# A change to a kernel

A Trainium2 kernel in raw Bass. Each change is traced through the code before it is run; then its result is given, and at the end why.

## The inputs

From the reference program:

~~~python
kernel_name = 'mk_seq_postln_d1_jaxref_r4_9dc92a'
_drawn_inputs = setup_inputs
def setup_inputs(seed: int=0):
    np.random.seed(seed)
    _w = jnp.asarray
    def _L0_attn_setup():
        import jax, jax.numpy as jnp
        import numpy as np
        D_MODEL = 256
        D_STATE = 64
        EXPAND = 2
        D_INNER = D_MODEL * EXPAND
        DT_RANK = 32
        B, L = (4, 1024)
        key = jax.random.key(seed)
        ks = jax.random.split(key, 8)
        s = lambda fan_in: 1.0 / np.sqrt(fan_in)
        return {'x': jax.random.normal(ks[0], (B, L, D_MODEL), dtype=jnp.float32), 'W_in': jax.random.uniform(ks[1], (2 * D_INNER, D_MODEL), minval=-s(D_MODEL), maxval=s(D_MODEL)), 'conv_w': jax.random.uniform(ks[2], (D_INNER, 1, 4), minval=-s(4), maxval=s(4)), 'conv_b': jax.random.uniform(ks[3], (D_INNER,), minval=-s(4), maxval=s(4)), 'W_x': jax.random.uniform(ks[4], (DT_RANK + 2 * D_STATE, D_INNER), minval=-s(D_INNER), maxval=s(D_INNER)), 'W_dt': jax.random.uniform(ks[5], (D_INNER, DT_RANK), minval=-s(DT_RANK), maxval=s(DT_RANK)), 'b_dt': jax.random.uniform(ks[6], (D_INNER,), minval=-s(DT_RANK), maxval=s(DT_RANK)), 'W_out': jax.random.uniform(ks[7], (D_MODEL, D_INNER), minval=-s(D_INNER), maxval=s(D_INNER))}
    _L0_attn_in = _L0_attn_setup()
    def _L0_ffn_setup():
        import jax, jax.numpy as jnp
        import numpy as np
        E = 16
        K = 4
        NG = 4
        TG = 2
        SCALE = 2.5
        NORM_TOPK = True
        H = 256
        I = 128
        SH_I = I * 2
        B, S = (2, 512)
        key = jax.random.key(seed)
        ks = jax.random.split(key, 9)
        def w(k, shape, fan_in):
            return jax.random.normal(k, shape, jnp.float32) * (1.0 / np.sqrt(fan_in))
        return {'hidden_states': jax.random.normal(ks[0], (B, S, H), jnp.float32), 'gate_w': w(ks[1], (E, H), H), 'gate_bias': jnp.zeros((E,), jnp.float32), 'Wg': w(ks[2], (E, I, H), H), 'Wu': w(ks[3], (E, I, H), H), 'Wd': w(ks[4], (E, H, I), I), 'Ws_g': w(ks[5], (SH_I, H), H), 'Ws_u': w(ks[6], (SH_I, H), H), 'Ws_d': w(ks[7], (H, SH_I), SH_I)}
    _L0_ffn_in = _L0_ffn_setup()
    _d = {'L0_attn_x': _L0_attn_in['x'], 'L0_attn_W_in': _L0_attn_in['W_in'], 'L0_attn_conv_w': _L0_attn_in['conv_w'], 'L0_attn_conv_b': _L0_attn_in['conv_b'], 'L0_attn_W_x': _L0_attn_in['W_x'], 'L0_attn_W_dt': _L0_attn_in['W_dt'], 'L0_attn_b_dt': _L0_attn_in['b_dt'], 'L0_attn_W_out': _L0_attn_in['W_out'], 'L0_ffn_gate_w': _L0_ffn_in['gate_w'], 'L0_ffn_gate_bias': _L0_ffn_in['gate_bias'], 'L0_ffn_Wg': _L0_ffn_in['Wg'], 'L0_ffn_Wu': _L0_ffn_in['Wu'], 'L0_ffn_Wd': _L0_ffn_in['Wd'], 'L0_ffn_Ws_g': _L0_ffn_in['Ws_g'], 'L0_ffn_Ws_u': _L0_ffn_in['Ws_u'], 'L0_ffn_Ws_d': _L0_ffn_in['Ws_d']}
    _x0 = _d['L0_attn_x']
    _d['L0_attn_x'] = jax.random.normal(jax.random.fold_in(jax.random.key(seed), 1), (2, 2048, 256), dtype=_x0.dtype)
    del _x0
    return _d
def setup_inputs(seed=0):
    import zlib
    import numpy as np
    out = dict(_drawn_inputs(seed))
    spreads = {'L0_ffn_gate_bias': (0.0, 0.1)}
    factors = {'L0_attn_W_x': 6.592, 'L0_attn_W_dt': 6.322, 'L0_attn_b_dt': 5.03}
    for name, (base, spread) in spreads.items():
        noise = np.random.default_rng([zlib.crc32(name.encode()), seed]).standard_normal(out[name].shape)
        drawn = base * np.exp(spread * noise) if base else spread * noise
        out[name] = jnp.asarray(drawn.astype(out[name].dtype))
    for name, factor in factors.items():
        out[name] = (out[name] * factor).astype(out[name].dtype)
    return out
~~~

## The kernel

This version passes the check below. Parts that the changes do not touch are left out, as marked.

~~~python
import concourse.bass as bass
from concourse import mybir
from contextlib import ExitStack
P = 128
F32 = mybir.dt.float32
F32R = mybir.dt.float32r
BF16 = mybir.dt.bfloat16
I32 = mybir.dt.int32
ALU = mybir.AluOpType
ACT = mybir.ActivationFunctionType
AX_X = mybir.AxisListType.X
EPS = 1e-5
SCALE = 2.5
TOP = 4
# ... lines 15 to 18 left out
EXP_MAX = 2.0 ** 60
def mamba_moe(nc, x_tok, x_T, w_in_T, conv_w, conv_b, w_x_T, w_dt_T, b_dt, w_out_T,
              gate_w_T, gate_bias, wg_T, wu_T, wd_T, ws_g_T, ws_u_T, ws_d_T, out, seq_len):
    N, D = x_tok.shape
    DI = w_in_T.shape[1] // 2
    R = w_dt_T.shape[0]
    TAPS = conv_w.shape[2]
    E, _, I = wg_T.shape
    SH = ws_d_T.shape[0]
    T = 512
    NT = N // T
    SUB = T // P
    KD, KI, KS = D // P, DI // P, SH // P
    NG = 4
    EG = E // NG
    ROW = D + 2 * E
# ... lines 35 to 40 left out
    HTILES = -(-(N // HALVES * TOP // P + E) // (SUB * RING)) * SUB * RING
    NTILES = HALVES * HTILES
    HALO = TAPS - 1
    x_buf = nc.dram_tensor("x_buf", (HALVES * HALF, ROW), F32).ap()
    y_buf = nc.dram_tensor("y_buf", (TOP * N, D), F32).ap()
    with ExitStack() as ctx:
# ... lines 47 to 50 left out
        psum = ctx.enter_context(nc.psum_tensor("psum", [P, 8, T], F32))
        res = sb("res", [P, N // P, D])
        ident = sb("ident", [P, P])
# ... lines 54 to 65 left out
        row, row_end = sb("row", [P, SUB, ROW]), sb("row_end", [P, SUB, ROW])
# ... lines 67 to 76 left out
        raw_gu = sb("raw_gu", [P, E, KD, 2 * I], F32, p0)
        raw_d = sb("raw_d", [P, E, D], F32, p0)
        p1sb = lambda name, shape, dt=F32: sb(name, shape, dt, p0)
# ... lines 80 to 105 stand in the diff
        ones = p1sb("ones", [P, P], BF16)
        before = p1sb("before", [P, NG, NG])
        tok_row = p1sb("tok_row", [P, SUB])
        sg = p1sb("sg", [P, KS, T])
        sh = p1sb("sh", [P, KS, T])
# ... lines 111 to 125 left out
        pos8 = top8
# ... lines 127 to 132 stand in the diff
        t_hi, t_lo = ([p2sb(f"{n}{i}", [P, KD, T], F32R) for i in range(2)] for n in ("t_hi", "t_lo"))
        g_act = p2sb("g_act", [P, SUB, I])
        e_act = p2sb("e_act", [P, SUB, I])
        a_hi, a_lo = p2sb("a_hi", [P, T], F32R), p2sb("a_lo", [P, T], F32R)
        y_out = [p2sb(f"y_out{i}", [P, SUB, D]) for i in range(2)]
        assert 4 * KD * T + 2 * SUB * I + 2 * T + 2 * SUB * D == E * KD * 2 * I
        ew_d_lo = p2sb("ew_d_lo", [P, E, D], F32R)
# ... lines 140 to 159 stand in the diff
            tile_in0 tile_in1 tile_in2 tile_in3 t_mm t_h t_l gu_mm g_silu e_mul at_mm a_h a_l y_mm
# ... lines 161 to 171 left out
        def at_least(eng, name, n):
            if isinstance(n, int) and n <= 0:
                return
            eng.wait_ge(s[name], n)
# ... lines 176 to 179 left out
        NORM_STEPS = 4 + 3 * NEWTON
# ... lines 181 to 189 left out
        def is_first(j, u):
            return isinstance(j, int) and j == 0 and u == 0
        HQ, HB = HTILES // SUB, HTILES // SUB // RING
        NB = HALVES * HB
        HG = HT
# ... lines 195 to 214 left out
        def block_beside(j, u):
            first = isinstance(j, int) and j == NB - HG
# ... lines 217 to 234 left out
        def sum_of(g, i):
            return psum[:, 2 * (g - HG) + i // 2, (i % 2) * D:(i % 2 + 1) * D]
# ... lines 237 to 250 stand in the diff
        def _(sp_):
            sp_.dma_start(win_f, w_in_T.rearrange("(k p) n -> p k n", p=P)).then_inc(s["w_in_in"], 16)
            def load_x(t):
                at_least(sp_, "x_hi_done", t)
                at_least(sp_, "x_lo_done", t)
                sp_.dma_start(xT[:, :, :], x_T.rearrange("(k p) n -> p k n", p=P)[:, :, bass.ds(t * T, T)]) \
                   .then_inc(s["xT_in"], 16)
            def load_tok(t):
                at_least(sp_, "ln_in", 2 * t)
                sp_.dma_start(xtok, x_tok.rearrange("(n p) d -> p n d", p=P)[:, bass.ds(t * SUB, SUB), :]) \
                   .then_inc(s["xtok_in"], 16)
# ... lines 262 to 273 stand in the diff
            for i, w in enumerate((ws_g_T, ws_u_T)):
                sp_.dma_start(wsgu_f[:, :, i * SH:(i + 1) * SH],
                              w.rearrange("(k p) n -> p k n", p=P)).then_inc(s["w_sgu_in"], 16)
            sp_.dma_start(wsd[:, :, :], ws_d_T.rearrange("(k p) n -> p k n", p=P)).then_inc(s["w_sd_in"], 16)
# ... lines 278 to 303 left out
            at_least(sp_, "table_done", 2)
# ... lines 305 to 311 stand in the diff
                              [:, bass.ds(SUB * g + i, 1), :, :].squeeze(1)).then_inc(s[f"y_in{u}"], 16)
            def load_tiles(j, u):
                q, slot, turn, _ = quad(j, u)
# ... lines 315 to 320 stand in the diff
                       .then_inc(s[f"tile_in{slot}"], 16)
# ... lines 322 to 337 left out
        def _(pool):
# ... lines 339 to 357 left out
            nc.gpsimd.iota(tile_no[:, :], pattern=[[0, 1]], base=0, channel_multiplier=1,
# ... lines 359 to 382 stand in the diff
                at_least_alone(pool, "routed", t + 1)
                at_least_alone(pool, "row_x", t + 1)
                for b in range(SUB):
                    for k in range(TOP):
                        nc.gpsimd.indirect_dma_start(
                            out=x_buf, out_offset=bass.IndirectOffsetOnAxis(ap=row_id[:, b, k:k + 1], axis=0),
                            in_=row[:, b, :], in_offset=None).then_inc(s["sent"], 16)
            x_low(0)
# ... lines 391 to 397 stand in the diff
                if not first:
# ... lines 399 to 401 left out
                tile(t)
# ... lines 403 to 409 stand in the diff
                                        ALU.subtract).then_inc(s["ew_gu_low"], 1)
# ... lines 411 to 431 left out
        def split_mm(pe, o, w_hi, w_lo, v_hi, v_lo, start, stop):
            pe.matmul(o, w_hi, v_hi, start=start, stop=False)
            pe.matmul(o, w_hi, v_lo, start=False, stop=False)
# ... lines 435 to 456 stand in the diff
                at_least(pe, "x1T_h", t)
                at_least(pe, "x1T_l", t)
# ... lines 459 to 467 stand in the diff
                    o = psum[:, 4 + b // 2, (b % 2) * D:(b % 2 + 1) * D]
                    for c in range(KI):
                        mm = pe.matmul(o, m[:, c, b * P:(b + 1) * P], wout[:, c, :], start=c == 0, stop=c == KI - 1)
                    if b % 2:
                        mm.then_inc(s["wout_mm"], 1)
            def transposes(t):
                for b in range(SUB):
                    at_least(pe, "x1_done", SUB * t + b + 1)
                    for k in range(KD):
                        mm = pe.transpose(psum[:, 4 + k, b * P:(b + 1) * P], x1[:, b, k * P:(k + 1) * P], ident[:, :])
                mm.then_inc(s["xt_mm"], 1)
            def gate(t):
# ... lines 480 to 482 left out
                for b in range(SUB):
                    r = slice(b * P, (b + 1) * P)
                    for k in range(KD):
                        o = psum[:, 3, b * 2 * E:(b + 1) * 2 * E]
                        pe.matmul(o, x1T_hi[:, k, r], gw_split[:, k, :], start=k == 0, stop=False)
                        mm = pe.matmul(o, x1T_lo[:, k, r], gw_split[:, k, :], start=False, stop=k == KD - 1)
                mm.then_inc(s["gate_mm"], 1)
            def shared_up(t, i):
                at_least(pe, "res_done", 2 * t)
                at_least(pe, "h_done", KS * t + i)
                for j in range(2):
                    c = slice(j * SH + i * P, j * SH + (i + 1) * P)
                    for k in range(KD):
                        mm = split_mm(pe, psum[:, 6 + j, :], wsgu_hi[:, k, c], wsgu_lo[:, k, c],
                                      x1T_hi[:, k, :], x1T_lo[:, k, :], k == 0, k == KD - 1)
                mm.then_inc(s["sgu_mm"], 1)
            def ranks(t):
# ... lines 500 to 506 left out
                for b in range(SUB):
                    mm = pe.matmul(psum[:, 3, 3 * SUB * E:(3 * SUB + 1) * E], ones[:, :], sel16[:, b, :],
                                   start=b == 0, stop=b == SUB - 1)
                mm.then_inc(s["rank_mm"], 1)
            def shared_down(t):
                at_least(pe, "h_done", KS * (t + 1))
                for b in range(SUB):
                    o = psum[:, 6 + b // 2, (b % 2) * D:(b % 2 + 1) * D]
                    for c in range(KS):
                        mm = pe.matmul(o, sh[:, c, b * P:(b + 1) * P], wsd[:, c, :], start=c == 0, stop=c == KS - 1)
                    if b % 2:
                        mm.then_inc(s["sd_mm"], 1)
            def table_mm(h):
                at_least(pe, "table_step", TABLE_STEPS * (h + 1))
                for i, v in enumerate((tile_ef, tile_row)):
                    mm = pe.matmul(table_bank(h, i), v[:, :], ident[:, 0:HTILES], start=True, stop=True)
                mm.then_inc(s["table_mm"], 1)
# ... lines 524 to 540 stand in the diff
                    ranks(t - 1)
                if not last:
# ... lines 543 to 546 left out
                if not first:
                    shared_down(t - 1)
# ... lines 549 to 559 stand in the diff
            pe.wait_ge(s["gw_l"], 1)
            tile(0, first=True)
            pe.wait_ge(s["tri_ready"], 1)
            pe.wait_ge(s["ones_ready"], 1)
            pe.wait_ge(s["wsgu_h"], 1)
            pe.wait_ge(s["wsgu_l"], 1)
# ... lines 566 to 575 left out
            def turn_x(j, u):
                q, slot, turn, par = quad(j, u)
                at_least(pe, f"tile_in{slot}", 16 * SUB * (turn + 1))
                for k in range(KD):
                    at_least(pe, "t_l", KD * (q - 1) + k + 1)
                    for i in range(SUB):
                        mm = pe.transpose(psum[:, 2 + k, i * P:(i + 1) * P],
# ... lines 583 to 645 left out
            for g in range(HG, HALVES * HG):
                for i, (u, n) in enumerate(slots_of(g)):
                    at_least(pe, "y_paired", SUB * g + i + 1 - len(blocks_behind))
                    terms = (res[:, SUB * g + i, :], y_in[u][:, 0, :], y_in[u][:, 1, :])
                    for k, v in enumerate(terms):
                        mm = pe.matmul(sum_of(g, i), ident[:, :], v, start=k == 0, stop=k == len(terms) - 1)
                    mm.then_inc(s[f"y_used{u}"], 1)
        @block.scalar
        def _(act):
# ... lines 655 to 705 stand in the diff
                at_least(act, "sgu_mm", KS * t)
                A(x1T_hi[:, :, :], psum[:, 4:4 + KD, :], ACT.Copy).then_inc(s["x1T_h"], 1)
            def gate_exp(t):
                at_least(act, "gate_sum", t + 1)
# ... lines 710 to 759 stand in the diff
                    split_x(t + 2)
                if not last:
# ... lines 762 to 764 left out
                if last:
                    copy_row(t, row_end)
                gate_exp(t)
# ... lines 768 to 780 stand in the diff
            act.wait_ge(s["w_sgu_in"], 32)
            A(wsgu_hi[:, :, :], wsgu_f, ACT.Copy).then_inc(s["wsgu_h"], 1)
            act.wait_ge(s["win_l"], 1)
            act.wait_ge(s["wdt_l"], 1)
            act.wait_ge(s["wsgu_l"], 1)
# ... lines 786 to 790 left out
            tile(NT - 2, more=False)
# ... lines 792 to 799 stand in the diff
                q, slot, turn, par = quad(j, u)
                at_least(act, "t_mm", KD * q + k + 1)
                at_least(act, "gu_mm", q - 1)
                A(t_hi[par][:, k, :], psum[:, 2 + k, :], ACT.Copy).then_inc(s["t_h"], 1)
# ... lines 804 to 820 left out
            def out_norm(k):
                first, n = norm_blocks(k)
# ... lines 823 to 849 left out
        def _(dve):
            V = nc.vector
            def f32(ap):
                return ap.bitcast(F32)
            def inverse_root(v, neg_half, half_bits, y, h, name, n):
# ... lines 855 to 859 left out
                V.tensor_scalar(neg_half, v, -0.5, None, ALU.mult).then_inc(s[name], 1)
# ... lines 861 to 863 left out
                for i in range(NEWTON):
                    then(V.tensor_tensor(h, y, y, ALU.mult))
                    then(V.tensor_tensor(h, h, neg_half, ALU.mult))
# ... lines 867 to 903 stand in the diff
                    V.tensor_tensor(m[:, c, :], m[:, c, :], sp[:, c, :], ALU.mult).then_inc(s["y_done"], 1)
# ... lines 905 to 911 stand in the diff
                                           psum[:, 4 + h, :].rearrange("p (b d) -> p b d", d=D),
                                           ALU.mult, ALU.add).then_inc(s["ln_in"], 1)
                for b in range(SUB):
                    at_least(dve, "ln_in", 2 * t + b // 2 + 1)
                    V.bn_stats(stats[:, b, :], x1[:, b, :]).then_inc(s["bn"], 1)
                for b in range(SUB):
                    at_least_alone(dve, "bn", SUB * t + b + 1)
                    V.bn_aggr(mv[:, b, :], stats[:, b, :]).then_inc(s["bn_mv"], 1)
                dve.wait_ge(s["bn_mv"], SUB * (t + 1))
                n = NORM_STEPS * t
                V.tensor_scalar(var[:, :], mv[:, :, 1], EPS, None, ALU.add).then_inc(s["norm_step"], 1)
                dve.wait_ge(s["norm_step"], n + 1)
                inverse_root(var[:, :], neg_half[:, :], half_bits[:, :], rstd[:, :], newton[:, :], "norm_step", n + 1)
                for b in range(SUB):
                    V.tensor_scalar(x1[:, b, :], x1[:, b, :], mv[:, b, 0:1], rstd[:, b:b + 1],
                                    ALU.subtract, ALU.mult).then_inc(s["x1_done"], 1)
            def x1T_low(t):
                at_least(dve, "x1T_h", t + 1)
                V.tensor_tensor(x1T_lo[:, :, :], psum[:, 4:4 + KD, :], f32(x1T_hi[:, :, :]), ALU.subtract) \
# ... lines 931 to 946 stand in the diff
                done[0] += 1
                ins.then_inc(s["route_step"], 1)
# ... lines 949 to 1060 left out
            def tile(t, first=False, last=False, more=True):
                if not last:
# ... lines 1063 to 1084 stand in the diff
                    if last:
# ... lines 1086 to 1091 left out
                if not first:
                    residual(t - 1)
# ... lines 1094 to 1100 stand in the diff
            V.memset(ones_f[:, :, :], 1.0).then_inc(s["pre_zero"], 1)
            V.memset(block_start[:, :, 1:E], 1.0).then_inc(s["pre_zero"], 1)
            V.memset(block_start[:, :, 0:1], 0.0).then_inc(s["pre_zero"], 1)
# ... lines 1104 to 1114 stand in the diff
            dve.wait_ge(s["wsgu_h"], 1)
            V.tensor_tensor(wsgu_lo[:, :, :], wsgu_f, f32(wsgu_hi[:, :, :]), ALU.subtract).then_inc(s["wsgu_l"], 1)
# ... lines 1117 to 1172 left out
            def norm(k):
                first, n = norm_blocks(k)
                steps = NORM_STEPS * k
# ... lines 1176 to 1188 left out
            def iteration(j, u):
# ... lines 1190 to 1192 left out
                if u + 2 < quads_left(j):
# ... lines 1194 to 1200 stand in the diff
                    if u == RING - 1:
# ... lines 1202 to 1266 left out
~~~

## The check

Each version is built for the chip and then run in the instruction-level simulator with its race detector on. The run must end, and the outputs must be finite and agree with the reference within bounds. A version can fail by a data race, a semaphore race, a deadlock, NaN or inf, wrong values, a read of memory that it has not written, or a refusal by the build. The simulator fills memory that was never written with NaN and refuses most reads of bytes that still belong to an earlier tile.

## Change 1, to the kernel above

~~~diff
--- before.py
+++ after.py
@@ -80,26 +80,25 @@
         win_hi, win_lo = (p1sb(n, [P, KD, 2 * DI], F32R) for n in ("win_hi", "win_lo"))
         xT = p1sb("xT", [P, KD, T])
         x_hi, x_lo = (p1sb(n, [P, KD, T], F32R) for n in ("x_hi", "x_lo"))
-        xs = p1sb("xs", [P, KI, HALO + T])
         xc = p1sb("xc", [P, KI, T])
         zs = p1sb("zs", [P, KI, T])
         m = p1sb("m", [P, KI, T])
         sp = p1sb("sp", [P, KI, T])
-        wx = p1sb("wx", [P, KI, 2 * R])
-        wdt_hi = p1sb("wdt_hi", [2 * R, DI], F32R)
-        wdt_lo = p1sb("wdt_lo", [R, DI], F32R)
+        KDT = 3 * R + 2
+        wx = p1sb("wx", [P, KI, 3 * R])
+        wdt = p1sb("wdt", [KDT, DI], F32R)
         wout = p1sb("wout", [P, KI, D])
-        dt = p1sb("dt", [2 * R, T], F32R)
+        dt = p1sb("dt", [KDT, T], F32R)
+        halo_x = p1sb("halo_x", [P, KI, HALO])
+        halo_3, halo_2, halo_1 = (p1sb(f"halo_{n}", [P, KI, n]) for n in (3, 2, 1))
         x1 = p1sb("x1", [P, SUB, D])
         x1T_hi, x1T_lo = (p1sb(n, [P, KD, T], F32R) for n in ("x1T_hi", "x1T_lo"))
         gw = p1sb("gw", [P, KD, E])
         gw_split = p1sb("gw_split", [P, KD, 2 * E], F32R)
         gw_hi, gw_lo = (gw_split[:, :, i * E:(i + 1) * E] for i in range(2))
-        wsgu_hi, wsgu_lo = (p1sb(n, [P, KD, 2 * SH], F32R) for n in ("wsgu_hi", "wsgu_lo"))
         wsd = p1sb("wsd", [P, KS, D])
         cw_taps = p1sb("cw_taps", [P, KI, TAPS])
         cbias = p1sb("cbias", [P, KI])
-        dtbias = p1sb("dtbias", [P, KI])
         gbias = p1sb("gbias", [P, E])
         keep = p1sb("keep", [P, NT])
         tri = p1sb("tri", [P, P], BF16)
@@ -127,6 +126,7 @@
         nabove, wsum = p1sb("nabove", [P, SUB]), p1sb("wsum", [P, SUB])
         ones_f = p1sb("ones_f", S3)
         block_start = p1sb("block_start", S3)
+        wsgu_hi, wsgu_lo = (p1sb(n, [P, KD, 2 * SH], F32R) for n in ("wsgu_hi", "wsgu_lo"))
         p0.close()
         p2 = ctx.enter_context(ExitStack())
         p2sb = lambda name, shape, dt=F32: sb(name, shape, dt, p2)
@@ -140,20 +140,21 @@
         ew_gu_hi, ew_gu_lo = (p2sb(n, [P, E, KD, 2 * I], F32R) for n in ("ew_gu_hi", "ew_gu_lo"))
         y_id = [p2sb(f"y_id{i}", [P, SUB], I32) for i in range(RING)]
         tiles_in = p2sb("tiles_in", [P, RING, SUB, ROW])
+        y_in = [p2sb(f"y_in{i}", [P, TOP, D]) for i in range(SUB)]
         ew_d_hi = p2sb("ew_d_hi", [P, E, D], F32R)
-        y_in = [p2sb(f"y_in{i}", [P, TOP, D]) for i in range(SUB)]
         p2.close()
         p3 = ctx.enter_context(ExitStack())
         y_in += [sb(f"y_in{i}", [P, TOP, D], F32, p3) for i in range(SUB, 2 * SUB)]
         win_f = sp[:, :, :].rearrange("p a b -> p (a b)").rearrange("p (k n) -> p k n", k=KD)
         wsgu_f = sh[:, :, :]
-        wdt_f = sg[0:2 * R, 0, :]
+        wdt_f = sg[0:KDT, 0, :]
         names = """w_in_in w_x_in w_dt_in w_out_in gate_in w_sgu_in w_sd_in consts_in
-            win_h win_l wdt_h wdt_l gw_h gw_l wsgu_h wsgu_l
+            win_h win_l wdt_h wdt_l wdt_step gw_h gw_l wsgu_h wsgu_l
             ones_ready keep_one keep_ready pre_zero id_zero id_ready tri_one tri_ready before_one before_ready const_ready
-            xT_in xtok_in x_hi_done x_lo_done s1_mm s1_evac halo_done conv_step tap_done conv_step_pool xc_done m_done
-            wx_mm dt_hi dt_lo wdt_mm exp_done exp_clamped ln_done sp_done y_done
-            wout_mm ln_in bn bn_mv norm_step x1_done x1_twice xt_mm x1T_h x1T_l
+            xT_in xtok_in x_hi_done x_lo_done x_mm z_mm x_evac z_evac halo_in halo_step halo_done conv_step halo_added
+            xc_done m_done
+            wx_mm dt_hi dt_lo dt_ones wdt_mm abs_done exp_done ln_done sp_done y_done
+            wout_mm ln_in bn bn_mv norm_step x1_done xt_mm x1T_h x1T_l
             gate_mm gate_sum gate_exp route_step sel_done rank_mm routed row_x sent
             sgu_mm ssilu h_done sd_mm res_done
             raw_in table_step table_mm table_done pad_at_done pad_ready pads_out ew_hi ew_gu_low ew_d_low
@@ -237,14 +238,10 @@
         PART = E // 4
         gu_parts = [slice(i * PART, (i + 1) * PART) for i in range(4)]
         d_parts = [slice(0, E // 2), slice(E // 2, E)]
-        CONV_DVE = KI // 2
-        STEPS_DVE, STEPS_POOL = HALO * CONV_DVE, HALO * (KI - CONV_DVE)
-        tap_out = [sg[:, 0, :], sg[:, 1, :], sh[:, 0, :], sh[:, 1, :], zs[:, 2, :], zs[:, 3, :]]
-        assert len(tap_out) == STEPS_POOL
-        def tap_added(eng, t, n):
-            if isinstance(t, int) and not 0 < t < NT:
-                return
-            at_least(eng, "conv_step_pool", STEPS_POOL * t + n)
+        HALO_STEPS = 5
+        def x_bank(c):
+            return c % 2
+        Z_BANK = 2
         block = ctx.enter_context(nc.Block())
         taps = cw_taps
         @block.sync
@@ -262,12 +259,15 @@
             load_x(0)
             sp_.dma_start(cw_taps[:, :, :], conv_w).then_inc(s["consts_in"], 16)
             sp_.dma_start(cbias[:, :], conv_b).then_inc(s["consts_in"], 16)
-            sp_.dma_start(dtbias[:, :], b_dt).then_inc(s["consts_in"], 16)
             sp_.dma_start(gbias[:, :], gate_bias.to_broadcast([P, E])).then_inc(s["consts_in"], 16)
-            for i in range(2):
+            for i in range(3):
                 sp_.dma_start(wx[:, :, i * R:(i + 1) * R],
                               w_x_T.rearrange("(k p) n -> p k n", p=P)[:, :, 0:R]).then_inc(s["w_x_in"], 16)
                 sp_.dma_start(wdt_f[i * R:(i + 1) * R, :], w_dt_T).then_inc(s["w_dt_in"], 16)
+            with nc.allow_non_contiguous_dma(reason="one row of 512 biases, once"):
+                for i in range(2):
+                    sp_.dma_start(wdt_f[3 * R + i:3 * R + i + 1, :].rearrange("o (c p) -> o c p", p=P),
+                                  b_dt.rearrange("p c -> c p").unsqueeze(0)).then_inc(s["w_dt_in"], 16)
             sp_.dma_start(wout[:, :, :], w_out_T.rearrange("(k p) n -> p k n", p=P)).then_inc(s["w_out_in"], 16)
             load_tok(0)
             sp_.dma_start(gw[:, :, :], gate_w_T.rearrange("(k p) n -> p k n", p=P)).then_inc(s["gate_in"], 16)
@@ -305,7 +305,6 @@
             at_least(sp_, "wout_mm", 2 * NT)
             at_least(sp_, "xt_mm", NT)
             at_least(sp_, "row_x", NT)
-            at_least(sp_, "x1_twice", NT)
             def load_results(g, i, u, n):
                 at_least(sp_, f"y_used{u}", n - 1)
                 sp_.dma_start(y_in[u][:, :, :], y_buf.rearrange("(k n p) d -> p n k d", k=TOP, p=P)
@@ -315,6 +314,10 @@
                 if isinstance(j, int) and j == HB and u == 0:
                     rows_sent(1)
                     at_least(sp_, "table_done", 4)
+                if is_first(j, u - 2):
+                    at_least(sp_, "x1T_l", NT)
+                    at_least(sp_, "gate_mm", NT)
+                    at_least(sp_, "sgu_mm", KS * NT)
                 at_least(sp_, "y_id_done", SUB * (q - RING + 1))
                 for i, first in enumerate(table_values(sp_, tile_at, q, HALVES * HALF - P)):
                     sp_.dma_start(tiles_in[:, slot, i, :], x_buf[bass.ds(first, P), :]) \
@@ -359,24 +362,17 @@
                            allow_small_or_imprecise_dtypes=True).then_inc(s["const_ready"], 1)
             nc.gpsimd.memset(pad_row[:, 0:D + E], 0.0)
             nc.gpsimd.memset(pad_row[:, D + E:ROW], float(TOP * N)).then_inc(s["pad_ready"], 1)
-            def conv(t):
-                for n in range(STEPS_POOL):
-                    c = CONV_DVE + n // HALO
-                    at_least(pool, "tap_done", STEPS_POOL * (t - 1) + n + 1)
-                    if n % HALO:
-                        tap_added(pool, t, n)
-                    nc.gpsimd.tensor_tensor(xc[:, c, :], xc[:, c, :], tap_out[n], ALU.add) \
-                             .then_inc(s["conv_step_pool"], 1)
             def gate_product(t):
                 for c in range(KI):
                     at_least(pool, "xc_done", KI * t + c + 1)
-                    at_least(pool, "s1_evac", 2 * KI * t + KI + c + 1)
+                    at_least(pool, "z_evac", KI * t + c + 1)
                     if c == 0:
                         at_least(pool, "wout_mm", 2 * t)
                     nc.gpsimd.tensor_tensor(m[:, c, :], xc[:, c, :], zs[:, c, :], ALU.mult).then_inc(s["m_done"], 1)
             def x_low(t):
                 at_least(pool, "x_hi_done", t + 1)
-                at_least(pool, "s1_mm", 2 * KI * t)
+                at_least(pool, "x_mm", KI * t)
+                at_least(pool, "z_mm", KI * t)
                 nc.gpsimd.tensor_tensor(x_lo[:, :, :], xT[:, :, :], x_hi[:, :, :].bitcast(F32), ALU.subtract) \
                          .then_inc(s["x_lo_done"], 1)
             def send(t, row=row, row_id=row_id):
@@ -391,7 +387,6 @@
             x_low(1)
             gate_product(0)
             def tile(t, first=False, more=True):
-                conv(t + 1)
                 gate_product(t + 1)
                 if more:
                     x_low(t + 2)
@@ -403,7 +398,7 @@
             tile(NT - 2, more=False)
             for i in range(len(gu_parts)):
                 r = gu_parts[i]
-                if i >= len(gu_parts) // 2:
+                if i >= 1:
                     at_least(pool, "wout_mm", 2 * NT)
                 at_least(pool, "ew_hi", i + 1)
                 nc.gpsimd.tensor_tensor(ew_gu_lo[:, r, :, :], raw_gu[:, r, :, :], ew_gu_hi[:, r, :, :].bitcast(F32),
@@ -435,22 +430,30 @@
             return pe.matmul(o, w_lo, v_hi, start=False, stop=stop)
         @block.tensor
         def _(pe):
-            def in_proj(t, chunks):
-                for j in chunks:
-                    if j == 0:
-                        at_least(pe, "x_hi_done", t + 1)
-                        at_least(pe, "x_lo_done", t + 1)
-                    at_least(pe, "s1_evac", 2 * KI * t + j - 1)
-                    for k in range(KD):
-                        mm = split_mm(pe, psum[:, j % 2, :], win_hi[:, k, j * P:(j + 1) * P],
-                                      win_lo[:, k, j * P:(j + 1) * P], x_hi[:, k, :], x_lo[:, k, :],
-                                      k == 0, k == KD - 1)
-                    mm.then_inc(s["s1_mm"], 1)
+            def project(o, t, j):
+                for k in range(KD):
+                    mm = split_mm(pe, o, win_hi[:, k, j * P:(j + 1) * P], win_lo[:, k, j * P:(j + 1) * P],
+                                  x_hi[:, k, :], x_lo[:, k, :], k == 0, k == KD - 1)
+                return mm
+            def x_proj(t, c):
+                if c == 0:
+                    at_least(pe, "x_hi_done", t + 1)
+                    at_least(pe, "x_lo_done", t + 1)
+                at_least(pe, "conv_step", HALO * (KI * t + c - 1))
+                at_least(pe, "halo_in", KI * t + c - 1)
+                project(psum[:, x_bank(c), :], t, c).then_inc(s["x_mm"], 1)
+            def z_proj(t, c):
+                if c == 0:
+                    at_least(pe, "dt_lo", t)
+                else:
+                    at_least(pe, "z_evac", KI * t + c)
+                project(psum[:, Z_BANK, :], t, KI + c).then_inc(s["z_mm"], 1)
             def dt_in(t):
-                at_least(pe, "dt_lo", t)
+                at_least(pe, "z_evac", KI * (t + 1))
                 for c in range(KI):
                     at_least(pe, "xc_done", KI * t + c + 1)
-                    mm = pe.matmul(psum[0:2 * R, 2, :], wx[:, c, :], xc[:, c, :], start=c == 0, stop=c == KI - 1)
+                    mm = pe.matmul(psum[0:3 * R, Z_BANK, :], wx[:, c, :], xc[:, c, :],
+                                   start=c == 0, stop=c == KI - 1)
                 mm.then_inc(s["wx_mm"], 1)
             def dt_out(t, chunks):
                 at_least(pe, "dt_lo", t + 1)
@@ -459,9 +462,8 @@
                 for c in chunks:
                     if c >= 2:
                         at_least(pe, "sp_done", KI * t + c - 1)
-                    pe.matmul(psum[:, 4 + c % 2, :], wdt_hi[:, c * P:(c + 1) * P], dt[:, :], start=True, stop=False)
-                    pe.matmul(psum[:, 4 + c % 2, :], wdt_lo[:, c * P:(c + 1) * P], dt[0:R, :],
-                              start=False, stop=True).then_inc(s["wdt_mm"], 1)
+                    pe.matmul(psum[:, 4 + c % 2, :], wdt[:, c * P:(c + 1) * P], dt[:, :],
+                              start=True, stop=True).then_inc(s["wdt_mm"], 1)
             def out_proj(t):
                 at_least(pe, "y_done", KI * (t + 1))
                 for b in range(SUB):
@@ -524,17 +526,24 @@
             def tile(t, first=False, last=False):
                 dt_out(t, range(0, 2))
                 if not last:
-                    in_proj(t + 1, range(0, KI))
+                    x_proj(t + 1, 0)
+                    x_proj(t + 1, 1)
                 dt_out(t, range(2, KI))
+                if not last:
+                    z_proj(t + 1, 0)
                 if not first:
                     shared_up(t - 1, 0)
                 if not last:
-                    in_proj(t + 1, range(KI, KI + 2))
+                    z_proj(t + 1, 1)
+                    x_proj(t + 1, 2)
                 out_proj(t)
                 if not last:
-                    in_proj(t + 1, range(KI + 2, 2 * KI))
+                    x_proj(t + 1, 3)
+                    z_proj(t + 1, 2)
                 if not first:
                     shared_up(t - 1, 1)
+                if not last:
+                    z_proj(t + 1, 3)
                 if last:
                     table_mm(0)
                 if not first and not last:
@@ -549,11 +558,18 @@
                 gate(t)
             pe.wait_ge(s["win_h"], 1)
             pe.wait_ge(s["win_l"], 1)
-            in_proj(0, range(2 * KI))
-            pe.wait_ge(s["w_x_in"], 32)
+            for c in range(2):
+                x_proj(0, c)
+            for c in range(2):
+                z_proj(0, c)
+            for c in range(2, KI):
+                x_proj(0, c)
+                z_proj(0, c)
+            pe.wait_ge(s["w_x_in"], 48)
             dt_in(0)
             pe.wait_ge(s["wdt_h"], 1)
             pe.wait_ge(s["wdt_l"], 1)
+            pe.wait_ge(s["dt_ones"], 1)
             pe.wait_ge(s["w_out_in"], 16)
             pe.wait_ge(s["id_ready"], 1)
             pe.wait_ge(s["gw_h"], 1)
@@ -655,51 +671,41 @@
             A = nc.scalar.activation
             def split_x(t):
                 at_least(act, "xT_in", 16 * (t + 1))
-                at_least(act, "s1_mm", 2 * KI * t)
+                at_least(act, "x_mm", KI * t)
+                at_least(act, "z_mm", KI * t)
                 A(x_hi[:, :, :], xT[:, :, :], ACT.Copy).then_inc(s["x_hi_done"], 1)
             def conv_in(t, chunks):
                 for c in chunks:
-                    at_least(act, "s1_mm", 2 * KI * t + c + 1)
+                    at_least(act, "x_mm", KI * t + c + 1)
                     at_least(act, "halo_done", t + 1)
                     at_least(act, "m_done", KI * t)
                     at_least(act, "wx_mm", t)
-                    A(xs[:, c, HALO:HALO + T], psum[:, c % 2, :], ACT.Copy)
-                    A(xc[:, c, :], psum[:, c % 2, :], ACT.Identity, bias=cbias[:, c:c + 1],
-                      scale=taps[:, c, HALO:HALO + 1]).then_inc(s["s1_evac"], 1)
-            def taps_out(t, steps):
-                for n in steps:
-                    c, k = CONV_DVE + n // HALO, n % HALO
-                    at_least(act, "s1_evac", 2 * KI * t + c + 1)
-                    at_least(act, "m_done", KI * t)
-                    at_least(act, "h_done", KS * (t - 2))
-                    at_least(act, "sd_mm", 2 * (t - 2))
-                    A(tap_out[n], xs[:, c, k:k + T], ACT.Copy, scale=taps[:, c, k:k + 1]).then_inc(s["tap_done"], 1)
+                    A(xc[:, c, :], psum[:, x_bank(c), :], ACT.Identity, bias=cbias[:, c:c + 1],
+                      scale=taps[:, c, HALO:HALO + 1]).then_inc(s["x_evac"], 1)
+                    A(halo_x[:, c, :], psum[:, x_bank(c), T - HALO:T], ACT.Copy).then_inc(s["halo_in"], 1)
             def silu_z(t, chunks):
                 for c in chunks:
-                    if c >= 2:
-                        tap_added(act, t, len(tap_out) - KI + c + 1)
-                    at_least(act, "s1_mm", 2 * KI * t + KI + c + 1)
+                    at_least(act, "z_mm", KI * t + c + 1)
                     at_least(act, "m_done", KI * t)
-                    A(zs[:, c, :], psum[:, c % 2, :], ACT.Silu).then_inc(s["s1_evac"], 1)
-            def silu_xc(t):
-                for c in range(KI):
-                    if c < CONV_DVE:
-                        at_least(act, "conv_step", STEPS_DVE * t + HALO * (c + 1))
-                    else:
-                        at_least(act, "conv_step_pool", STEPS_POOL * t + HALO * (c - CONV_DVE + 1))
+                    A(zs[:, c, :], psum[:, Z_BANK, :], ACT.Silu).then_inc(s["z_evac"], 1)
+            def silu_xc(t, chunks):
+                for c in chunks:
+                    at_least(act, "halo_added", 2 * t + c // 2 + 1)
                     A(xc[:, c, :], xc[:, c, :], ACT.Silu).then_inc(s["xc_done"], 1)
             def dt_high(t):
                 at_least(act, "wx_mm", t + 1)
                 at_least(act, "wdt_mm", KI * t)
-                A(dt[:, :], psum[0:2 * R, 2, :], ACT.Copy).then_inc(s["dt_hi"], 1)
-            def exps(t, chunks):
+                A(dt[0:3 * R, :], psum[0:3 * R, Z_BANK, :], ACT.Copy).then_inc(s["dt_hi"], 1)
+            def log_part(t, chunks):
                 for c in chunks:
                     at_least(act, "wdt_mm", KI * t + c + 1)
                     at_least(act, "y_done", KI * t)
-                    A(sp[:, c, :], psum[:, 4 + c % 2, :], ACT.Exp, bias=dtbias[:, c:c + 1]).then_inc(s["exp_done"], 1)
-            def logs(t, chunks):
+                    A(sp[:, c, :], psum[:, 4 + c % 2, :], ACT.Abs).then_inc(s["abs_done"], 1)
                 for c in chunks:
-                    at_least(act, "exp_clamped", KI * t + c + 1)
+                    at_least(act, "abs_done", KI * t + c + 1)
+                    A(sp[:, c, :], sp[:, c, :], ACT.Exp, scale=-1.0).then_inc(s["exp_done"], 1)
+                for c in chunks:
+                    at_least(act, "exp_done", KI * t + c + 1)
                     A(sp[:, c, :], sp[:, c, :], ACT.Ln, bias=1.0).then_inc(s["ln_done"], 1)
             def x1T_high(t):
                 at_least(act, "xt_mm", t + 1)
@@ -710,50 +716,50 @@
                 A(score[:, :, :], score[:, :, :], ACT.Exp, scale=-1.0).then_inc(s["gate_exp"], 1)
             def shared_silu(t, i):
                 at_least(act, "sgu_mm", KS * t + i + 1)
-                tap_added(act, t + 2, i + 1)
                 A(sg[:, i, :], psum[:, 6, :], ACT.Silu).then_inc(s["ssilu"], 1)
             def copy_row(t, row=row):
                 at_least(act, "x1_done", SUB * (t + 1))
                 if row is not row_end:
                     at_least(act, "sent", 16 * SUB * TOP * t)
+                    at_least(act, "res_done", 2 * t)
                 A(row[:, :, 0:D], x1[:, :, :], ACT.Copy).then_inc(s["row_x"], 1)
-                A(res[:, bass.ds(t * SUB, SUB), :], x1[:, :, :], ACT.Copy, scale=2.0).then_inc(s["x1_twice"], 1)
             def weights_high(i):
                 at_least(act, "raw_in", 16 * 3 * E)
-                at_least(act, "s1_mm", 2 * KI * NT)
+                at_least(act, "x_mm", KI * NT)
+                at_least(act, "z_mm", KI * NT)
                 at_least(act, "m_done", KI * NT)
                 at_least(act, "wx_mm", NT)
                 A(ew_gu_hi[:, gu_parts[i], :, :], raw_gu[:, gu_parts[i], :, :], ACT.Copy).then_inc(s["ew_hi"], 1)
             def tile(t, first=False, last=False, more=True):
-                exps(t, range(0, 2))
-                if not last:
-                    conv_in(t + 1, range(0, 1))
-                logs(t, range(0, 2))
-                if not last:
-                    conv_in(t + 1, range(1, KI))
-                exps(t, range(2, KI))
-                if not last:
-                    taps_out(t + 1, range(0, 1))
-                logs(t, range(2, KI))
-                if not last:
-                    taps_out(t + 1, range(1, STEPS_POOL))
+                log_part(t, range(0, 2))
+                if not last:
+                    conv_in(t + 1, range(0, 2))
+                log_part(t, range(2, KI))
                 if last:
                     weights_high(0)
+                if not last:
+                    silu_z(t + 1, range(0, 1))
                 if not first:
                     shared_silu(t - 1, 0)
+                if not last:
+                    silu_z(t + 1, range(1, 2))
                 if last:
                     weights_high(1)
                 if not last:
-                    silu_z(t + 1, range(0, 2))
+                    conv_in(t + 1, range(2, 3))
+                    silu_xc(t + 1, range(0, 2))
                 if not first:
                     copy_row(t - 1)
                 if last:
                     weights_high(2)
                 if not last:
-                    silu_xc(t + 1)
-                    silu_z(t + 1, range(2, KI))
+                    conv_in(t + 1, range(3, KI))
+                    silu_z(t + 1, range(2, 3))
                 if not first:
                     shared_silu(t - 1, 1)
+                if not last:
+                    silu_z(t + 1, range(3, KI))
+                    silu_xc(t + 1, range(2, KI))
                 if last:
                     weights_high(3)
                 if more:
@@ -768,13 +774,16 @@
             act.wait_ge(s["w_in_in"], 16)
             A(win_hi[:, :, :], win_f, ACT.Copy).then_inc(s["win_h"], 1)
             split_x(0)
-            act.wait_ge(s["consts_in"], 64)
-            conv_in(0, range(KI))
-            silu_z(0, range(KI))
+            act.wait_ge(s["consts_in"], 48)
+            conv_in(0, range(0, 2))
+            silu_z(0, range(0, 2))
+            for c in range(2, KI):
+                conv_in(0, range(c, c + 1))
+                silu_z(0, range(c, c + 1))
             split_x(1)
-            silu_xc(0)
-            act.wait_ge(s["w_dt_in"], 32)
-            A(wdt_hi[:, :], wdt_f, ACT.Copy).then_inc(s["wdt_h"], 1)
+            silu_xc(0, range(KI))
+            act.wait_ge(s["w_dt_in"], 80)
+            A(wdt[:, :], wdt_f, ACT.Copy).then_inc(s["wdt_h"], 1)
             dt_high(0)
             act.wait_ge(s["gate_in"], 16)
             A(gw_hi, gw[:, :, :], ACT.Copy).then_inc(s["gw_h"], 1)
@@ -792,8 +801,7 @@
             tile(NT - 1, last=True, more=False)
             shared_silu(NT - 1, 0)
             shared_silu(NT - 1, 1)
-            at_least(act, "row_x", NT)
-            at_least(act, "x1_twice", NT)
+            at_least(act, "sgu_mm", KS * NT)
             for r in d_parts:
                 A(ew_d_hi[:, r, :], raw_d[:, r, :], ACT.Copy).then_inc(s["ew_hi"], 1)
             def x_high(j, u, k):
@@ -867,37 +875,47 @@
                     then(V.scalar_tensor_tensor(y, h, 1.5, y, ALU.add, ALU.mult))
                 return n
             def halo(t):
-                at_least(dve, "conv_step", STEPS_DVE * t)
-                at_least(dve, "conv_step_pool", STEPS_POOL * t)
-                at_least(dve, "s1_evac", 2 * KI * (t - 1) + KI)
-                V.tensor_scalar(xs[:, :, 0:HALO], xs[:, :, T:T + HALO], keep[:, bass.ds(t, 1)], None, ALU.mult) \
-                 .then_inc(s["halo_done"], 1)
-            def conv(t, chunks):
-                for c in chunks:
-                    for k in range(HALO):
-                        n = STEPS_DVE * t + HALO * c + k
-                        if k == 0:
-                            at_least(dve, "s1_evac", 2 * KI * t + c + 1)
-                            at_least(dve, "halo_done", t + 1)
-                        elif c < CONV_DVE:
-                            at_least(dve, "conv_step", n)
-                        else:
-                            at_least(dve, "conv_step_pool", n - STEPS_DVE)
-                        V.scalar_tensor_tensor(xc[:, c, :], xs[:, c, k:k + T], taps[:, c, k:k + 1], xc[:, c, :],
-                                               ALU.mult, ALU.add).then_inc(s["conv_step"] if c < CONV_DVE else s["conv_step_pool"], 1)
+                n = HALO_STEPS * t
+                at_least(dve, "halo_in", KI * t)
+                at_least(dve, "halo_added", 2 * t)
+                for h, k in ((halo_3, 0), (halo_2, 1), (halo_1, 2)):
+                    ins = V.scalar_tensor_tensor(h[:, :, :], halo_x[:, :, k:HALO], keep[:, bass.ds(t, 1)],
+                                                 taps[:, :, k:k + 1].to_broadcast([P, KI, HALO - k]),
+                                                 ALU.mult, ALU.mult)
+                    ins.then_inc(s["halo_step"], 1)
+                at_least(dve, "halo_step", n + 2)
+                V.tensor_tensor(halo_3[:, :, 0:2], halo_3[:, :, 0:2], halo_2[:, :, :], ALU.add) \
+                 .then_inc(s["halo_step"], 1)
+                at_least(dve, "halo_step", n + 4)
+                V.tensor_tensor(halo_3[:, :, 0:1], halo_3[:, :, 0:1], halo_1[:, :, :], ALU.add) \
+                 .then_inc(s["halo_step"], 1)
+                at_least(dve, "halo_step", n + HALO_STEPS)
+                V.tensor_copy(halo_2[:, 0, 0:1], halo_1[:, 0, :]).then_inc(s["halo_done"], 1)
+            def conv(t, c):
+                n = HALO * (KI * t + c)
+                at_least(dve, "x_evac", KI * t + c + 1)
+                at_least(dve, "halo_in", KI * t + c + 1)
+                for d in range(1, HALO + 1):
+                    if d > 1:
+                        at_least(dve, "conv_step", n + d - 1)
+                    V.scalar_tensor_tensor(xc[:, c, d:T], psum[:, x_bank(c), 0:T - d],
+                                           taps[:, c, HALO - d:HALO - d + 1], xc[:, c, d:T],
+                                           ALU.mult, ALU.add).then_inc(s["conv_step"], 1)
+            def conv_halo(t, i):
+                at_least(dve, "conv_step", HALO * (KI * t + 2 * i + 2))
+                at_least(dve, "halo_step", HALO_STEPS * (t + 1))
+                c = slice(2 * i, 2 * i + 2)
+                V.tensor_tensor(xc[:, c, 0:HALO], xc[:, c, 0:HALO], halo_3[:, c, :], ALU.add) \
+                 .then_inc(s["halo_added"], 1)
             def dt_low(t):
                 at_least(dve, "dt_hi", t + 1)
                 V.tensor_tensor(dt[R:2 * R, :], psum[R:2 * R, 2, :], f32(dt[R:2 * R, :]), ALU.subtract) \
                  .then_inc(s["dt_lo"], 1)
-            def clamp(t, chunks):
-                for c in chunks:
-                    at_least(dve, "exp_done", KI * t + c + 1)
-                    V.tensor_scalar(sp[:, c, :], sp[:, c, :], EXP_MAX, None, ALU.min).then_inc(s["exp_clamped"], 1)
             def softplus(t, chunks):
                 for c in chunks:
                     at_least(dve, "ln_done", KI * t + c + 1)
-                    V.scalar_tensor_tensor(sp[:, c, :], psum[:, 4 + c % 2, :], dtbias[:, c:c + 1], sp[:, c, :],
-                                           ALU.add, ALU.max).then_inc(s["sp_done"], 1)
+                    V.scalar_tensor_tensor(sp[:, c, :], psum[:, 4 + c % 2, :], 0.0, sp[:, c, :],
+                                           ALU.max, ALU.add).then_inc(s["sp_done"], 1)
                 for c in chunks:
                     at_least(dve, "sp_done", KI * t + c + 1)
                     at_least(dve, "m_done", KI * t + c + 1)
@@ -905,7 +923,6 @@
             def layer_norm(t):
                 at_least(dve, "xtok_in", 16 * (t + 1))
                 at_least(dve, "row_x", t)
-                at_least(dve, "x1_twice", t)
                 for h in range(2):
                     at_least(dve, "wout_mm", 2 * t + h + 1)
                     V.scalar_tensor_tensor(x1[:, 2 * h:2 * h + 2, :], xtok[:, 2 * h:2 * h + 2, :], 2.0,
@@ -931,16 +948,15 @@
                  .then_inc(s["x1T_l"], 1)
             def shared_act(t, i):
                 at_least(dve, "ssilu", KS * t + i + 1)
-                tap_added(dve, t + 2, KS + i + 1)
                 at_least(dve, "sd_mm", 2 * t)
                 V.tensor_tensor(sh[:, i, :], sg[:, i, :], psum[:, 7, :], ALU.mult).then_inc(s["h_done"], 1)
-            def residual(t):
+            def residual(t, row=row):
+                at_least(dve, "row_x", t + 1)
                 for h in range(2):
                     at_least(dve, "sd_mm", 2 * t + h + 1)
-                    at_least(dve, "x1_twice", t + 1)
-                    r = res[:, bass.ds(t * SUB + 2 * h, 2), :]
-                    V.tensor_tensor(r, r, psum[:, 6 + h, :].rearrange("p (b d) -> p b d", d=D), ALU.add) \
-                     .then_inc(s["res_done"], 1)
+                    V.scalar_tensor_tensor(res[:, bass.ds(t * SUB + 2 * h, 2), :], row[:, 2 * h:2 * h + 2, 0:D], 2.0,
+                                           psum[:, 6 + h, :].rearrange("p (b d) -> p b d", d=D),
+                                           ALU.mult, ALU.add).then_inc(s["res_done"], 1)
             done = [0]
             STEPS = 45
             def step(ins, t, wait=True, alone=False):
@@ -1063,22 +1079,24 @@
                     halo(t + 1)
                 if not first:
                     route(t - 1)
-                clamp(t, range(0, 2))
+                softplus(t, range(0, 2))
+                if not last:
+                    conv(t + 1, 0)
+                softplus(t, range(2, KI))
+                if not last:
+                    conv(t + 1, 1)
+                    conv_halo(t + 1, 0)
                 if not first:
                     pick(t - 1)
-                softplus(t, range(0, 2))
-                if not last:
-                    conv(t + 1, range(0, 1))
-                clamp(t, range(2, KI))
-                softplus(t, range(2, KI))
-                if not last:
-                    conv(t + 1, range(1, 2))
-                if not first:
                     shared_act(t - 1, 0)
                     if last:
                         table(0)
                     if not last:
                         choose(t - 1)
+                if not last:
+                    conv(t + 1, 2)
+                    conv(t + 1, 3)
+                    conv_halo(t + 1, 1)
                 layer_norm(t)
                 if not first:
                     shared_act(t - 1, 1)
@@ -1094,7 +1112,8 @@
             dve.wait_ge(s["win_h"], 1)
             V.tensor_tensor(win_lo[:, :, :], win_f, f32(win_hi[:, :, :]), ALU.subtract).then_inc(s["win_l"], 1)
             V.memset(keep[:, :], 1.0).then_inc(s["keep_one"], 1)
-            V.memset(xs[:, :, T:T + HALO], 0.0).then_inc(s["keep_one"], 1)
+            V.memset(halo_x[:, :, :], 0.0).then_inc(s["keep_one"], 1)
+            V.memset(dt[3 * R:KDT, :].bitcast(F32), 1.0).then_inc(s["dt_ones"], 1)
             dve.wait_ge(s["keep_one"], 2)
             for t in range(0, NT, seq_len // T):
                 V.memset(keep[:, t:t + 1], 0.0).then_inc(s["keep_ready"], 1)
@@ -1104,11 +1123,23 @@
             for v in ends:
                 V.memset(v[:, 0:8], 0.0).then_inc(s["pre_zero"], 1)
             dve.wait_ge(s["keep_ready"], N // seq_len)
-            dve.wait_ge(s["consts_in"], 64)
+            dve.wait_ge(s["consts_in"], 48)
             halo(0)
-            conv(0, range(KI))
+            for c in range(KI):
+                conv(0, c)
+                if c % 2:
+                    conv_halo(0, c // 2)
             dve.wait_ge(s["wdt_h"], 1)
-            V.tensor_tensor(wdt_lo[:, :], wdt_f[0:R, :], f32(wdt_hi[0:R, :]), ALU.subtract).then_inc(s["wdt_l"], 1)
+            dve.wait_ge(s["id_ready"], 1)
+            low, bias = slice(2 * R, 3 * R), slice(3 * R, KDT)
+            V.tensor_tensor(wdt_f[bias, :], wdt_f[bias, :], f32(wdt[bias, :]), ALU.subtract).then_inc(s["wdt_step"], 1)
+            V.tensor_scalar(wdt[bias, :], f32(wdt[bias, :]), ident[bias, 3 * R:3 * R + 1], None, ALU.mult) \
+             .then_inc(s["wdt_step"], 1)
+            dve.wait_ge(s["wdt_step"], 2)
+            V.scalar_tensor_tensor(wdt[bias, :], wdt_f[bias, :], ident[bias, 3 * R + 1:3 * R + 2], f32(wdt[bias, :]),
+                                   ALU.mult, ALU.add).then_inc(s["wdt_step"], 1)
+            dve.wait_ge(s["wdt_step"], 3)
+            V.tensor_tensor(wdt[low, :], wdt_f[low, :], f32(wdt[low, :]), ALU.subtract).then_inc(s["wdt_l"], 1)
             dt_low(0)
             dve.wait_ge(s["gw_h"], 1)
             V.tensor_tensor(gw_lo, gw[:, :, :], f32(gw_hi), ALU.subtract).then_inc(s["gw_l"], 1)
@@ -1194,7 +1225,7 @@
                     for k in range(KD):
                         x_low(j, u + 2, k)
                 if is_first(j, u):
-                    residual(NT - 1)
+                    residual(NT - 1, row_end)
                 act_low(j, u)
                 result_rows(j, u, experts)
                 if isinstance(j, int) and j == 0:
~~~

### Trace

1. The hunks in order.
 - Allocation, p1: `xs`, `dtbias`, `wdt_hi/lo` go. `wdt`, `dt` become 98 rows (KDT = 3*32+2) and `wx` 96 columns. `halo_x`, `halo_3/2/1` are new. `wsgu_hi/lo` move to the end of p1.
 - Allocation, p2: `y_in` (4) now stands before `ew_d_hi`.
 - Semaphores: `s1_*` splits into `x_mm z_mm x_evac z_evac`. New are `halo_in halo_step halo_added dt_ones wdt_step abs_done`; `x1_twice`, `tap_done`, `exp_clamped` and `conv_step_pool` go.
 - SP: three constant loads, three copies of W_x and W_dt, two bias rows, and new waits at `is_first(j, u - 2)`.
 - Pool: `conv` removed, threshold `i >= 1` for `wout_mm`.
 - PE: `x_proj` in banks 0/1, `z_proj` and `dt_in` in bank 2, one dt matmul, new order.
 - ACT: `conv_in`, `log_part` (Abs, Exp, Ln), order, `copy_row`.
 - DVE: halo terms, conv out of PSUM, softplus, residual from `row`, `wdt` preparation.

2. Convolution values. Position p needs tap k times x[p+k-3]. `conv` with d=1 adds x[p-1]*tap 2, d=2 tap 1, d=3 tap 0. `halo_3[j]` = tap0*halo_x[j], `halo_2[j]` = tap1*halo_x[j+1], `halo_1` = tap2*halo_x[2]. The two adds give position 0 three terms, position 1 two, position 2 one. This is right. `keep` is the per-partition scalar, and `halo_x` is zeroed and waited on through `keep_one` 2.

3. Halo hazards. `halo(t)` waits `halo_in` 4t, so tile t-1's columns are there. The adds wait n+2 and n+4, which covers their operands. `conv_in(t)` rewrites `halo_x` only after `halo_done` t+1. `halo(t)` rewrites `halo_3` only after `halo_added` 2t. Closed.

4. Banks 0/1. For t=1, c=0, `x_proj` waits `conv_step` 3*3=9 and `halo_in` 3, so tile 0's c=0..2 are finished and bank 0 is free. c=1 waits 12 and 4, so bank 1 is free. DVE's conv waits `halo_in`, so ACT has left the bank before DVE reads it. No collision.

5. Bank 2. `z_proj(t,0)` waits `dt_lo` t, so the last reader of the dt result is done. c>0 waits `z_evac` 4t+c. `dt_in` waits `z_evac` 4(t+1). ACT's `dt_high` precedes `dt_low` through `dt_hi`. Closed.

6. Does the new order lock? Setup: PE runs x0 x1 z0 z1 x2 z2 x3 z3; ACT evacuates in that order; DVE's conv(0,0) releases x2. Middle tile: x2 of t+1 needs conv(t+1,0), which DVE runs after softplus 0 and 1. dt_out 2 needs `sp_done` 4t+1, also early. `out_proj(t)` needs `y_done` 4(t+1), which softplus 2 and 3 complete. x3 needs conv(t+1,1), ahead of `pick` and `choose`. z3 needs z2's evacuation, which on ACT follows conv_in 3. Even if `choose` needs the ranks, which the left-out lines do not show, nothing before `ranks` on PE needs conv(t+1,2). No cycle appears.

7. dt weights. Rows 0..31 are hi(W) against hi(d), 32..63 hi(W) against lo(d), and 64..95 W-hi(W) against hi(d). Row 96: step 2 multiplies hi(b) by ident[96,96]=1. Row 97: hi(b)*0, then + lo(b)*ident[97,97]. The ones rows complete the bias. `w_dt_in` is 5*16=80, `w_x_in` 48, `consts_in` 48. Starts at 32, 64 and 96 are quadrant starts. The memset of `dt[3 * R:KDT, :]` writes 1.0 through an F32 view. The Trainium skill does not say whether a build check minds that; the value is exact.

8. Softplus. ln(1+exp(-|v|)) + max(v,0) is right and cannot overflow. Each ACT step waits on the preceding one. DVE's later read of banks 4/5 follows both Abs reads by way of `ln_done`.

9. Residual. It reads `row` after `row_x` t+1. `copy_row(t)` waits `res_done` 2t before rewriting. The last tile uses `row_end` in both `copy_row` and `residual(NT - 1, row_end)`. Closed.

10. The p1/p2 overlay must be recomputed, since p2 reuses p1's bytes. The assert makes the first p2 group equal `raw_gu`, and `ew_d_lo` equals `raw_d`, so `ew_gu_hi` starts at p1's base. Ends of p1 buffers in bytes: win 16384, xT 20480, x_lo 28672, xc 36864, zs 45056, m 53248, sp 61440, wx 62976, wdt 65024, wout 69120, dt 71168, halos 71312, x1 75408, x1T_lo 83600, gw 83728, gw_split 83984, wsd 86032.

11. `ew_gu_hi` 0..32768 reaches win, xT, x_hi, x_lo, xc. `weights_high` waits `x_mm`, `z_mm`, `m_done`, `wx_mm`: covered. `ew_gu_lo` part 0, 32768..40960, lies on xc and zs: covered through `ew_hi`. Part 1 reaches m (45056), and `if i >= 1` waits `wout_mm` 2NT: covered. Part 3 ends 65536 in wout: covered.

12. `y_id` takes 4*16=64, to 65600. `tiles_in` is RING*SUB*ROW*4; the names `tile_in0`..`tile_in3` give RING 4, ROW = 256+32 = 288, so 18432, to 84032. Slots of 4608: slot 0 to 70208 (wout, dt), slot 1 to 74816 (dt, halos, x1), slot 2 to 79424 (x1, x1T_hi, x1T_lo), slot 3 to 84032. Slots 0 and 1 are covered by `wout_mm`, `xt_mm`, `row_x`. Slot 2 is covered by the new waits `x1T_l`, `gate_mm`, `sgu_mm`.

13. Does slot 3 stay inside those buffers? `gw_split` ends at 83984 and slot 3 at 84032, so 48 bytes lie on `wsd[:, 0, 0:12]`. If allocation pads to 32 bytes, p1's halos take 192, `wsd` starts at 84032, and `y_id` takes 128, so `tiles_in` ends at 84096: 64 bytes of overlap. Padding to 64 gives 84096 against 84224. The overlap holds in each case.

14. Who reads `wsd` last? `shared_down(NT-1)` does: `pe.matmul(o, sh..., wsd[:, c, :], ...)`, after `h_done` KS*NT, with `sd_mm` as its completion. That `h_done` comes from DVE after the ACT silu that itself follows `sgu_mm` KS*NT, so it is later than the `x1T_l`, `gate_mm` and `sgu_mm` counts SP waits on.

15. What orders SP's load for q=3? `y_id_done` SUB*(3-4+1)=0, which `at_least` skips. Earlier printed waits, after those in `load_x` and `load_tok`, are `table_done` 2, `wout_mm`, `xt_mm`, `row_x`, then `x1T_l`, `gate_mm` and `sgu_mm` KS*NT at u=2. None of these is `sd_mm` or `res_done`. The DMA into `tiles_in[:, 3, 3, :]` is therefore unordered with PE's read of `wsd[:, 0, 0:12]`. The SP loop around `load_tiles` is left out, so a further wait there cannot be excluded. In the earlier layout `tiles_in` ended inside x1 (x1 to 85040), so no `sd_mm` wait had been needed.

16. Remaining overlay. `y_in` covers wsd, sg, sh and is loaded late. `ew_d_hi` runs from 100416 over part of `wsgu`. ACT waits `sgu_mm`; the routing temporaries' sizes are left out.

17. Weighing. Arithmetic, banks, counts and queue order close. The open fault is the q=3 tile load over the first bytes of `wsd` while the last shared down projection may still be due. No printed wait orders the pair. The forecast is a data race, softened only by the unseen SP loop.

Verdict before the run: it fails with a data race (chance of passing: 35 in 100).

### Result

The version read memory that it had not written, or went out of bounds.

~~~text
RuntimeError: Attempt to read data for sbuf tensor wsd (id: 50) accessed memory that's potentially conflicting with
  - tiles_in (line 48, 
~~~

## Trying a fix

Steps 13 to 15 found this fault: the message, cut after "(line 48,", names a read of `wsd` against `tiles_in`, the pair of the 48 to 128 shared bytes. A repair can part them; moving `wsd` needs no wait whose place in left-out loops is unknown.

~~~diff
--- before.py
+++ after.py
@@ -97,7 +97,7 @@
         gw_split = p1sb("gw_split", [P, KD, 2 * E], F32R)
         gw_hi, gw_lo = (gw_split[:, :, i * E:(i + 1) * E] for i in range(2))
-        wsd = p1sb("wsd", [P, KS, D])
         cw_taps = p1sb("cw_taps", [P, KI, TAPS])
         cbias = p1sb("cbias", [P, KI])
+        wsd = p1sb("wsd", [P, KS, D])
         gbias = p1sb("gbias", [P, E])
         keep = p1sb("keep", [P, NT])
~~~

`cw_taps` (64 bytes) and `cbias` (16) now take the tail of slot 3, at each padding that step 13 tried. Their last convolution reads precede `wout_mm` 2*NT, which SP already awaits. Buffers from `gbias` on keep their addresses and the total stays. The risk is a second overlay fault that this one hid, or a late `y_in` load; the layout itself should hold. Chance of passing: 77 in 100.

The patched version passed the check.

The pass confirms that parting `wsd` from `tiles_in` clears the refusal; the patched version was not run on a chip. The patch cures the fault by layout, adds no wait and gives up nothing. One clause of the forecast is too wide: "at each padding". `cbias` lies under slot 3 with 64-byte padding, not with 32-byte padding or none. An `sd_mm` wait before slot 3's load is another place to mend, subject to left-out loops.

## Why change 1 failed

The rule is that bytes reused by the second phase may be written only after the last use, read or write, of those bytes through every first-phase buffer on them, unless the writing instruction itself makes that last read in place. It follows from `p0.close()` before the second phase's allocations. Before the change, the larger first-phase buffers kept the end of the tiles inside `x1`, whose readers SP already waited for.

A chip would be exposed too: the code lets the DMA replace weights before PE reads them, and the Trainium skill's architecture page calls unsynced access to the same memory a real hazard.

The trace in hindsight. The forecast kind of failure was wrong, though steps 12 to 15 found the right bytes and the missing order. Step 17 went wrong: "The forecast is a data race". It assumed that the race detector would speak first. The check as stated also "refuses most reads of bytes that still belong to an earlier tile", and `tiles_in` and `wsd` are two differently named tensors over one range.

The trace never asked which report fits if the load lands before `pe.matmul(o, sh[:, c, b * P:(b + 1) * P], wsd[:, c, :], ...)`. The printed order made that schedule plausible, since PE's read still needs the ACT silu and the DVE product after SP's last new wait.

One placement in step 12 is off: slot 2 ends at 79424, inside `x1T_hi` (75408 to 79504), so `x1T_lo` lies under slot 3 and not under slot 2. This does not change the finding, since slot 3 is loaded after the same waits. The patched version keeps those waits and moves only the small constants and `wsd`.

To carry over. When a change resizes or reorders buffers whose bytes a later phase reuses, recompute where each later buffer starts and ends, and check that each write into it is ordered after the last use of every earlier buffer on the bytes written, unless the writing instruction itself makes that last read in place. If it does not, and the two are separately named tensors, consider the refusal of a read over another tensor's bytes as well as a race report.
